# A change to a kernel

A Trainium2 kernel in Tile for eight cores. Each change is traced through the code before it is run; then its result is given, and at the end why.

## The inputs

From the reference program:

~~~python
kernel_name = 'mk_xattn_ffn_d1_seqx_r4_d2e700'
~~~

The reference program's inputs, by name, type and shape, before any split over the cores:

~~~text
x: bfloat16 [4, 512, 256]
ctx_1024: bfloat16 [4, 64, 256]
L0_xattn_Wq: bfloat16 [256, 256]
L0_xattn_bq: bfloat16 [256]
L0_xattn_Wk: bfloat16 [256, 256]
L0_xattn_bk: bfloat16 [256]
L0_xattn_Wv: bfloat16 [256, 256]
L0_xattn_bv: bfloat16 [256]
L0_xattn_We: bfloat16 [256, 256]
L0_xattn_be: bfloat16 [256]
L0_ffn_router_w: bfloat16 [256, 8]
L0_ffn_router_b: bfloat16 [8]
L0_ffn_expert_up: bfloat16 [8, 1024, 256]
L0_ffn_expert_down: bfloat16 [8, 256, 1024]
~~~

## The kernel

This version passes the check below.

~~~python
import contextlib
from concourse import mybir
from concourse import bass
ACT = mybir.ActivationFunctionType
ALU = mybir.AluOpType
AX = mybir.AxisListType
ET = mybir.EngineType
BF = mybir.dt.bfloat16
F32 = mybir.dt.float32
I32 = mybir.dt.int32
U32 = mybir.dt.uint32
def input_shard_spec():
    return {
        "x": (("core_a", "core_b"), "hbm", None),
        "ctx_1024": (("core_a", "core_b"), None, None),
        "L0_ffn_expert_up": (None, ("core_a", "core_b", "hbm"), None),
        "L0_ffn_expert_down": (None, None, ("core_a", "core_b", "hbm")),
    }
def kernel(tc, ins, outs):
    nc = tc.nc
    x = ins["x"]
    ctx = ins["ctx_1024"]
    pre = "L0_xattn_"
    out = outs[0]
    NE = 8
    with contextlib.ExitStack() as es:
        cp = es.enter_context(tc.sbuf_pool(name="consts", bufs=1))
        wp = es.enter_context(tc.sbuf_pool(name="weights", bufs=1))
        sp = es.enter_context(tc.sbuf_pool(name="work", bufs=1))
        hp = es.enter_context(tc.sbuf_pool(name="hid", bufs=5))
        pS = es.enter_context(tc.psum_pool(name="pS", bufs=2))
        pO = es.enter_context(tc.psum_pool(name="pO", bufs=1))
        pB = es.enter_context(tc.psum_pool(name="pB", bufs=2))
        es.enter_context(tc.manual_schedule(engines={ET.PE, ET.Activation, ET.DVE, ET.Pool, ET.SP}))
        def ps_s(shape, dt, name):
            return pS.tile(shape, dt, name=name, tag="s")
        def ps_o(i, shape, dt, name):
            return pO.tile(shape, dt, name=name, tag=f"o{i}")
        def ps_b(shape, dt, name):
            return pB.tile(shape, dt, name=name, tag="b")
        xt = sp.tile([128, 2, 256], BF, name="xt")
        ctx_sb = sp.tile([64, 256], BF, name="ctx_sb")
        wq = wp.tile([128, 2, 256], BF, name="wq")
        wk = wp.tile([128, 2, 256], BF, name="wk")
        wv = wp.tile([128, 2, 256], BF, name="wv")
        we = wp.tile([128, 2, 256], BF, name="we")
        rw = wp.tile([128, 2, 8], BF, name="rw")
        bqb = cp.tile([128, 256], BF, name="bqb")
        bkb = cp.tile([128, 256], BF, name="bkb")
        bvb = cp.tile([128, 256], BF, name="bvb")
        beb = cp.tile([128, 256], BF, name="beb")
        rbb = cp.tile([128, 8], BF, name="rbb")
        def wview(n):
            return ins[n][:, :].rearrange("(k p) d -> p k d", p=128)
        def bview(n, w):
            return ins[n][:].rearrange("(o d) -> o d", o=1).to_broadcast([128, w])
        nc.scalar.preload_act_table_set("natural_log_exp_and_others")
        up_nat = wp.tile([128, NE, 256], BF, name="up_nat")
        dn_nat = wp.tile([128, 2, NE, 128], BF, name="dn_nat")
        nc.sync.dma_start(out=xt[:], in_=x[0].rearrange("(t p) d -> p t d", p=128))
        nc.scalar.dma_start(out=ctx_sb[:], in_=ctx[0])
        nc.sync.dma_start(out=wq[:], in_=wview(pre + "Wq"))
        nc.scalar.dma_start(out=wk[:], in_=wview(pre + "Wk"))
        nc.sync.dma_start(out=up_nat[:], in_=ins["L0_ffn_expert_up"][:, :, :].rearrange("e f d -> f e d"))
        nc.scalar.dma_start(out=bkb[:], in_=bview(pre + "bk", 256))
        nc.scalar.dma_start(out=bqb[:], in_=bview(pre + "bq", 256))
        nc.sync.dma_start(out=wv[:], in_=wview(pre + "Wv"))
        nc.sync.dma_start(out=bvb[:], in_=bview(pre + "bv", 256))
        for k in range(2):
            nc.sync.dma_start(out=dn_nat[:, k], in_=ins["L0_ffn_expert_down"][:, k * 128:(k + 1) * 128, :].rearrange("e p f -> p e f"))
        nc.sync.dma_start(out=rw[:], in_=ins["L0_ffn_router_w"][:, :].rearrange("(k p) e -> p k e", p=128))
        nc.sync.dma_start(out=rbb[:], in_=bview("L0_ffn_router_b", 8))
        nc.sync.dma_start(out=we[:], in_=wview(pre + "We"))
        nc.sync.dma_start(out=beb[:], in_=bview(pre + "be", 256))
        ident = cp.tile([128, 128], BF, name="ident")
        tri = cp.tile([128, 128], BF, name="tri")
        ones = cp.tile([128, 128], BF, name="ones")
        one0 = cp.tile([128, 256], BF, name="one0")
        zer = cp.tile([128, 512], BF, name="zer")
        mask = cp.tile([128, 8], BF, name="mask")
        sel = cp.tile([128, 4, 2, 64], BF, name="sel")
        iota256 = cp.tile([128, 256], BF, name="iota256")
        iota512 = cp.tile([128, 512], mybir.dt.int16, name="iota512")
        outTs = sp.tile([128, 2, 768], BF, name="outTs")
        iota8 = cp.tile([128, 8], F32, name="iota8")
        eps = cp.tile([128, 1], F32, name="eps")
        zero8 = cp.tile([128, 8], F32, name="zero8")
        vbd = sp.tile([128, 8, 2, 17], BF, name="vbd")
        negm = sp.tile([128, 2, 2, 128], BF, name="negm")
        nc.vector.memset(eps[:], 1e-5)
        nc.vector.memset(one0[:], 0.0)
        nc.vector.memset(one0[0:1, :], 1.0)
        nc.vector.memset(vbd[:], 0.0)
        nc.vector.memset(vbd[0:64, :, 0, 16:17], 1.0)
        nc.vector.memset(vbd[64:128, :, 1, 16:17], 1.0)
        nc.vector.memset(negm[:], 0.0)
        nc.vector.memset(zero8[:], 0.0)
        nc.gpsimd.memset(ones[:], 1.0)
        nc.gpsimd.affine_select(out=ident[:], in_=ones[:], compare_op=ALU.is_equal, fill=0.0, base=0, pattern=[[-1, 128]], channel_multiplier=1)
        nc.gpsimd.memset(mask[:], 0.25)
        nc.gpsimd.affine_select(out=mask[:], in_=mask[:], compare_op=ALU.is_ge, fill=0.0, base=0, pattern=[[-16, 8]], channel_multiplier=1)
        nc.gpsimd.affine_select(out=mask[:], in_=mask[:], compare_op=ALU.is_ge, fill=0.0, base=15, pattern=[[16, 8]], channel_multiplier=-1)
        nc.gpsimd.memset(sel[:], 1.0)
        nc.gpsimd.affine_select(out=sel[:], in_=sel[:], compare_op=ALU.is_equal, fill=0.0, base=0, pattern=[[-2, 4], [-1, 2], [0, 64]], channel_multiplier=1)
        nc.gpsimd.affine_select(out=tri[:], in_=ones[:], compare_op=ALU.is_ge, fill=0.0, base=0, pattern=[[1, 128]], channel_multiplier=-1)
        nc.gpsimd.iota(iota8[:], pattern=[[1, 8]], base=0, channel_multiplier=0, allow_small_or_imprecise_dtypes=True)
        nc.gpsimd.iota(iota256[:], pattern=[[1, 256]], base=1, channel_multiplier=0, allow_small_or_imprecise_dtypes=True)
        every = sp.tile([128, 2, 8, 256], BF, name="every")
        up_groups = [(0, 2), (2, 4), (4, 6), (6, 8)]
        dn_groups = [(0, 2), (2, 4), (4, 6), (6, 7), (7, 8)]
        up_own = [wp.tile([128, 2, 2, 128], BF, name=f"up_own{g}") for g in range(4)]
        dn_own = [wp.tile([128, 2, 256], BF, name=f"dn_own{g}") for g in range(4)]
        up_all = [wp.tile([128, 8, (b - a) * 256], BF, name=f"up_all{g}") for g, (a, b) in enumerate(up_groups)]
        dn_all = [wp.tile([128, 8, (b - a) * 256], BF, name=f"dn_all{g}") for g, (a, b) in enumerate(dn_groups)]
        cc = es.enter_context(tc.collective(
            replica_groups=[list(range(8))], sems=11,
            shared_outs=[t_[:] for t_ in up_all] + [t_[:] for t_ in dn_all] + [every[:]]))
        sem_i = [0]
        def bcast(dst, src):
            cs = cc.sems[sem_i[0]]
            sem_i[0] += 1
            inc = cc.remote_dma_broadcast_einops(dst, src, remote_sem=cs, repeat="R p f -> S p R f")
            cc.wait_inc(cs, inc, acquire=[dst])
        def send_up(g):
            tp = ps_s([128, 2, 2, 128], BF, f"tp_up{g}")
            for k in range(2):
                for e in range(2):
                    nc.tensor.transpose(tp[:, k, e, :], up_nat[:, 2 * g + e, k * 128:(k + 1) * 128], ident[:])
            nc.scalar.copy(up_own[g][:], tp[:])
            bcast(up_all[g][:], up_own[g][:].rearrange("p k e f -> p (k e f)"))
        def send_dn(g):
            tp = ps_s([128, 2, 256], BF, f"tp_dn{g}")
            for e in range(2):
                for k in range(2):
                    nc.tensor.transpose(tp[:, e, k * 128:(k + 1) * 128], dn_nat[:, k, 2 * g + e, :], ident[:])
            nc.scalar.copy(dn_own[g][:], tp[:])
            if g < 3:
                bcast(dn_all[g][:], dn_own[g][:].rearrange("p e d -> p (e d)"))
            else:
                for e in range(2):
                    bcast(dn_all[3 + e][:], dn_own[g][:, e, :])
        def up_w(e, k, f):
            return up_all[e // 2][:, f, (k * 2 + e % 2) * 128:(k * 2 + e % 2 + 1) * 128]
        def dn_w(e, f, d):
            for g, (a, b) in enumerate(dn_groups):
                if a <= e < b:
                    return dn_all[g][:, f, (e - a) * 256 + d * 128:(e - a) * 256 + (d + 1) * 128]
        warm_ps = ps_o(1, [128, 512], F32, "warm")
        def warm(n):
            for r in range(n):
                nc.tensor.matmul(warm_ps[:, 0:128], ones[:], ones[:], start=True, stop=True)
        warm(19)
        ctxT = sp.tile([128, 2, 2, 64], BF, name="ctxT")
        tpc = ps_s([128, 2, 64], BF, "tp_ctx")
        for k in range(2):
            nc.tensor.transpose(tpc[:, k, :], ctx_sb[:, k * 128:(k + 1) * 128], ident[0:64, 0:64])
        nc.scalar.copy(ctxT[:], tpc[:].unsqueeze(2).to_broadcast([128, 2, 2, 64]))
        warm(8)
        def ln_stats(srcs, tag):
            st = sp.tile([128, 2, 6], F32, name=f"st_{tag}")
            mv = sp.tile([128, 2, 2], F32, name=f"mv_{tag}")
            rs = sp.tile([128, 2], F32, name=f"rs_{tag}")
            for t in range(2):
                nc.vector.bn_stats(out=st[:, t, :], in_=srcs[t])
                nc.vector.bn_aggr(out=mv[:, t, :], in_=st[:, t, :])
                nc.scalar.activation(rs[:, t:t + 1], mv[:, t, 1:2], ACT.Ln, bias=eps[:])
                nc.scalar.activation(rs[:, t:t + 1], rs[:, t:t + 1], ACT.Exp, scale=-0.5)
            return mv, rs
        xn = sp.tile([128, 2, 256], BF, name="xn")
        xnT = sp.tile([128, 2, 2, 128], BF, name="xnT")
        qT = sp.tile([128, 2, 2, 128], BF, name="qT")
        mv1, rs1 = ln_stats([xt[:, t, :] for t in range(2)], "a")
        kps = ps_s([128, 2, 64], F32, "kps")
        for m in range(2):
            for k in range(2):
                nc.tensor.matmul(kps[:, m, :], wk[:, k, m * 128:(m + 1) * 128], ctxT[:, k, 0, :], start=(m == 0 and k == 0), stop=False, skip_group_check=True)
        for t in range(2):
            nc.vector.tensor_scalar(out=xn[:, t, :], in0=xt[:, t, :], scalar1=mv1[:, t, 0:1], scalar2=rs1[:, t:t + 1], op0=ALU.subtract, op1=ALU.mult)
            tp = ps_b([128, 2, 128], BF, "tp_x")
            for k in range(2):
                nc.tensor.transpose(tp[:, k, :], xn[:, t, k * 128:(k + 1) * 128], ident[:])
            nc.scalar.copy(xnT[:, t], tp[:])
            if t == 0:
                for m in range(2):
                    nc.tensor.matmul(kps[:, m, :], bkb[:, m * 128:(m + 1) * 128], one0[:, 0:64], start=False, stop=True, skip_group_check=True)
        kbd = [sp.tile([128, 8, 64], BF, name=f"kbd{m}") for m in range(2)]
        for m in range(2):
            nc.vector.tensor_tensor(
                out=kbd[m][:], in0=kps[:, m, :].unsqueeze(1).to_broadcast([128, 8, 64]),
                in1=mask[:].unsqueeze(2).to_broadcast([128, 8, 64]), op=ALU.mult)
        qps = [ps_o(t, [128, 2, 128], F32, f"qps{t}") for t in range(2)]
        for t in range(2):
            for m in range(2):
                for k in range(2):
                    nc.tensor.matmul(qps[t][:, m, :], wq[:, k, m * 128:(m + 1) * 128], xnT[:, t, k, :], start=(m == 0 and k == 0), stop=False, skip_group_check=True)
            for m in range(2):
                nc.tensor.matmul(qps[t][:, m, :], bqb[:, m * 128:(m + 1) * 128], one0[:, 0:128], start=False, stop=True, skip_group_check=True)
            nc.scalar.copy(qT[:, :, t, :], qps[t][:])
        send_up(0)
        nmT = sp.tile([128, 2, 256], BF, name="nmT")
        STs = []
        def scores(g, t):
            S = ps_s([128, 8, 64], F32, f"S{g}{t}") if g == 0 else ps_o(t, [128, 8, 64], F32, f"S{g}{t}")
            nc.tensor.matmul(S[:].rearrange("p h s -> p (h s)"), qT[:, g, t, :], kbd[g][:].rearrange("p h s -> p (h s)"), start=True, stop=True)
            nc.vector.tensor_reduce(out=negm[:, t, g, 0:8], in_=S[:], axis=AX.X, op=ALU.max, negate=True)
        def st_first(g):
            ST = ps_b([128, 4, 256], F32, f"ST{g}")
            for jj in range(4):
                nc.tensor.matmul(ST[:, jj, :], kbd[g][:, 2 * jj:2 * jj + 2, :].rearrange("p h s -> p (h s)"),
                                 qT[:, g].rearrange("p t n -> p (t n)"), start=(jj % 2 == 0), stop=False, skip_group_check=True)
            STs.append(ST)
        def nm_transpose(g):
            tp = ps_s([128, 2, 128], BF, f"tp_m{g}")
            for t in range(2):
                nc.tensor.transpose(tp[:, t, :], negm[:, t, g, :], ident[:])
            if g == 0:
                nc.scalar.copy(nmT[:, g, :], tp[:].rearrange("p t n -> p (t n)"))
            else:
                nc.vector.tensor_copy(out=nmT[:, g, :], in_=tp[:].rearrange("p t n -> p (t n)"))
        eT = sp.tile([128, 8, 256], BF, name="eT")
        def st_second(g):
            for jj in range(4):
                nc.tensor.matmul(STs[g][:, jj, :], sel[:, jj].rearrange("p c s -> p (c s)"), nmT[:, g, :],
                                 start=False, stop=True, skip_group_check=True)
        def st_exp(g):
            for hf in range(2):
                nc.scalar.activation(eT[:, g * 4 + hf * 2:g * 4 + hf * 2 + 2, :], STs[g][:, hf * 2:hf * 2 + 2, :], ACT.Exp)
        vps = ps_b([128, 256], F32, "vps")
        for k in range(2):
            nc.tensor.matmul(vps[:], ctxT[:, k].rearrange("p c s -> p (c s)"), wv[:, k, :], start=(k == 0), stop=False)
        nc.tensor.matmul(vps[:], one0[:, 0:128], bvb[:], start=False, stop=True)
        scores(0, 0)
        scores(0, 1)
        for c in range(2):
            nc.scalar.copy(vbd[c * 64:(c + 1) * 64, :, c, 0:16],
                           vps[c * 64:(c + 1) * 64, :].rearrange("p (j c d) -> p j c d", c=2, d=16)[:, :, c, :])
        scores(1, 0)
        scores(1, 1)
        st_first(0)
        nm_transpose(0)
        st_first(1)
        st_second(0)
        st_exp(0)
        nc.gpsimd.iota(iota512[:], pattern=[[1, 512]], base=0, channel_multiplier=0, allow_small_or_imprecise_dtypes=True)
        nc.gpsimd.memset(zer[:], 0.0)
        nc.gpsimd.memset(outTs[:, :, 0:512], 0.0)
        nm_transpose(1)
        st_second(1)
        st_exp(1)
        send_dn(0)
        csum = ps_s([128, 8], F32, "csum")
        for k in range(2):
            nc.tensor.matmul(csum[:], ones[:], rw[:, k, :], start=(k == 0), stop=(k == 1))
        rwc = sp.tile([128, 2, 8], F32, name="rwc")
        rwh = sp.tile([128, 2, 8], BF, name="rwh")
        rwl = sp.tile([128, 2, 8], BF, name="rwl")
        nc.vector.scalar_tensor_tensor(out=rwc[:], in0=csum[:].unsqueeze(1).to_broadcast([128, 2, 8]), scalar=-1.0 / 256.0, in1=rw[:], op0=ALU.mult, op1=ALU.add)
        nc.vector.tensor_copy(out=rwh[:], in_=rwc[:])
        nc.vector.tensor_tensor(out=rwl[:], in0=rwc[:], in1=rwh[:], op=ALU.subtract)
        x2 = sp.tile([128, 2, 256], F32, name="x2")
        x2b = sp.tile([128, 2, 256], BF, name="x2b")
        xn2 = sp.tile([128, 2, 256], BF, name="xn2")
        x2T = sp.tile([128, 2, 2, 128], BF, name="x2T")
        oTs = sp.tile([128, 2, 2, 128], BF, name="oTs")
        def attn_av(g, t):
            ops = ps_o(t, [128, 4, 2, 17], F32, f"ops{g}{t}")
            for jj in range(4):
                j = g * 4 + jj
                nc.tensor.matmul(ops[:, jj].rearrange("p c d -> p (c d)"), eT[:, j, t * 128:(t + 1) * 128],
                                 vbd[:, j].rearrange("p c d -> p (c d)"), start=(jj == 0), stop=True, skip_group_check=True)
            rc = sp.tile([128, 8], F32, name=f"rc{g}{t}")
            o = sp.tile([128, 8, 16], BF, name=f"o{g}{t}")
            opv = ops[:].rearrange("p j c d -> p (j c) d")
            nc.vector.reciprocal(rc[:], opv[:, :, 16])
            nc.vector.tensor_tensor(out=o[:], in0=opv[:, :, 0:16], in1=rc[:].unsqueeze(2).to_broadcast([128, 8, 16]), op=ALU.mult)
            return o
        def attn_ot(g, t, o):
            tp = ps_s([128, 128], BF, f"tp_o{g}{t}")
            nc.tensor.transpose(tp[:], o[:].rearrange("p h d -> p (h d)"), ident[:])
            if g == 0 or t == 1:
                nc.vector.tensor_copy(out=oTs[:, g, t, :], in_=tp[:])
            else:
                nc.scalar.copy(oTs[:, g, t, :], tp[:])
        def attn_we(g, t):
            nc.tensor.matmul(aps[:, t, 0:256], oTs[:, g, t, :], we[:, g, :], start=False, stop=(g == 1), skip_group_check=True)
        send_up(1)
        o00 = attn_av(0, 0)
        o01 = attn_av(0, 1)
        attn_ot(0, 0, o00)
        attn_ot(0, 1, o01)
        aps = ps_b([128, 2, 512], F32, "aps")
        for t in range(2):
            nc.tensor.matmul(aps[:, t, 0:256], ident[:], xt[:, t, :], start=True, stop=False, skip_group_check=True)
            nc.tensor.matmul(aps[:, t, 0:256], one0[:, 0:128], beb[:], start=False, stop=False, skip_group_check=True)
        send_dn(1)
        attn_we(0, 0)
        attn_we(0, 1)
        o10 = attn_av(1, 0)
        o11 = attn_av(1, 1)
        attn_ot(1, 0, o10)
        attn_ot(1, 1, o11)
        attn_we(1, 0)
        attn_we(1, 1)
        send_up(2)
        oT_ps = [None, None]
        def zero_oT(i):
            oT_ps[i] = ps_o(i, [128, 2, 256], F32, f"oT_ps{i}")
            nc.tensor.matmul(oT_ps[i][:].rearrange("p d n -> p (d n)"), zer[:, 0:128], zer[:], start=True, stop=True)
        def rezero(i, n):
            for r in range(n):
                nc.tensor.matmul(oT_ps[i][:, r % 2, :], zer[:, 0:128], zer[:, 0:256], start=True, stop=True)
        zero_oT(1)
        for t in range(2):
            nc.scalar.copy(x2b[:, t, :], aps[:, t, 0:256])
        mv2, rs2 = ln_stats([aps[:, t, 0:256] for t in range(2)], "b")
        for t in range(2):
            tp = ps_s([128, 2, 128], BF, "tp_x2")
            for k in range(2):
                nc.tensor.transpose(tp[:, k, :], x2b[:, t, k * 128:(k + 1) * 128], ident[:])
            nc.vector.tensor_copy(out=x2T[:, t], in_=tp[:])
        send_dn(2)
        rezero(1, 2)
        lps = ps_o(0, [128, 2, 8], F32, "lps")
        for t in range(2):
            for k in range(2):
                for w_ in (rwh, rwl):
                    nc.tensor.matmul(lps[:, t, :], x2T[:, t, k, :], w_[:, k, :], start=(t == 0 and k == 0 and w_ is rwh), stop=(k == 1 and w_ is rwl), skip_group_check=True)
        lg = sp.tile([128, 2, 8], F32, name="lg")
        for t in range(2):
            nc.vector.scalar_tensor_tensor(out=lg[:, t, :], in0=lps[:, t, :], scalar=rs2[:, t:t + 1], in1=rbb[:], op0=ALU.mult, op1=ALU.add)
        nb2 = sp.tile([128, 2], F32, name="nb2")
        mx = sp.tile([128, 2, 8], F32, name="mx")
        mi = sp.tile([128, 2, 8], U32, name="mi")
        for t in range(2):
            nc.vector.max(out=mx[:, t, :], in_=lg[:, t, :])
        for t in range(2):
            nc.vector.max_index(out=mi[:, t, :], in_max=mx[:, t, :], in_values=lg[:, t, :])
        nmx = sp.tile([128, 2], F32, name="nmx")
        send_up(3)
        zero_oT(0)
        oh = sp.tile([128, 2, 2, 8], F32, name="oh")
        nc.vector.tensor_tensor(out=oh[:].rearrange("p t k e -> p t k e"),
                                in0=iota8[:].unsqueeze(1).unsqueeze(1).to_broadcast([128, 2, 2, 8]),
                                in1=mi[:, :, 0:2].unsqueeze(3).to_broadcast([128, 2, 2, 8]), op=ALU.is_equal)
        M = sp.tile([128, 2, 8], BF, name="M")
        nc.vector.tensor_tensor(out=M[:], in0=oh[:, :, 0, :], in1=oh[:, :, 1, :], op=ALU.add)
        nc.vector.tensor_scalar(out=nmx[:], in0=mx[:, :, 0], scalar1=-1.0, scalar2=None, op0=ALU.mult)
        nc.vector.scalar_tensor_tensor(out=nb2[:], in0=mv2[:, :, 0], scalar=-1.0, in1=rs2[:], op0=ALU.mult, op1=ALU.mult)
        ex = sp.tile([128, 2, 8], F32, name="ex")
        for t in range(2):
            nc.scalar.activation(ex[:, t, :], mx[:, t, :], ACT.Exp, bias=nmx[:, t:t + 1])
        for t in range(2):
            nc.scalar.activation(xn2[:, t, :], aps[:, t, 0:256], ACT.Identity, bias=nb2[:, t:t + 1], scale=rs2[:, t:t + 1])
        nc.scalar.preload_act_table(ACT.Gelu)
        rps = ps_s([128, 3, 8], F32, "rps")
        nc.tensor.matmul(rps[:, 2, :], ones[:], M[:, 0, :], start=True, stop=False, skip_group_check=True)
        nc.tensor.matmul(rps[:, 2, :], ones[:], M[:, 1, :], start=False, stop=True, skip_group_check=True)
        nc.tensor.matmul(rps[:, 0, :], tri[:], M[:, 0, :], start=False, stop=True, skip_group_check=True)
        nc.tensor.matmul(rps[:, 1, :], tri[:], M[:, 1, :], start=False, stop=False, skip_group_check=True)
        nc.tensor.matmul(rps[:, 1, :], ones[:], M[:, 0, :], start=False, stop=True, skip_group_check=True)
        cnt = sp.tile([128, 8], I32, name="cnt")
        ofi = sp.tile([128, 8], I32, name="ofi")
        nc.vector.tensor_scalar(out=cnt[:], in0=rps[:, 2, :], scalar1=1.0, scalar2=None, op0=ALU.max)
        rk = sp.tile([128, 2, 8], F32, name="rk")
        nc.vector.tensor_tensor(out=rk[:], in0=rps[:, 0:2, :], in1=M[:], op=ALU.mult)
        P = sp.tile([128, 2, NE, 256], BF, name="P")
        send_dn(3)
        def build_P(e, eng):
            for t in range(2):
                eng.tensor_scalar(out=P[:, t, e, :], in0=iota256[:], scalar1=rk[:, t, e:e + 1], scalar2=None, op0=ALU.is_equal)
        build_P(0, nc.vector)
        why = "counts are at least 1 and at most 256 by construction"
        _, cnt_pe = nc.values_load_multi_w_load_instructions(cnt[0:1, :], engines=[ET.PE], min_val=1, max_val=256, skip_runtime_bounds_check_because=why)
        _, cnt_ac = nc.values_load_multi_w_load_instructions(cnt[0:1, :], engines=[ET.Activation], min_val=1, max_val=256, skip_runtime_bounds_check_because=why)
        incl = sp.tile([128, 8], F32, name="incl")
        offs = sp.tile([128, 8], F32, name="offs")
        cf = sp.tile([128, 8], F32, name="cf")
        nc.vector.tensor_copy(out=cf[:], in_=rps[:, 2, :])
        build_P(1, nc.vector)
        nc.vector.tensor_tensor_scan(out=incl[:], data0=cf[:], data1=zero8[:], initial=0.0, op0=ALU.add, op1=ALU.add)
        build_P(2, nc.vector)
        nc.vector.tensor_tensor(out=offs[:], in0=incl[:], in1=cf[:], op=ALU.subtract)
        nc.vector.memset(offs[:, NE - 1:NE], 512.0)
        sm = sp.tile([128, 2], F32, name="sm")
        wt = sp.tile([128, 2, 2], F32, name="wt")
        nc.vector.tensor_reduce(out=sm[:], in_=ex[:], axis=AX.X, op=ALU.add)
        nc.vector.tensor_copy(out=ofi[:], in_=offs[:])
        nc.vector.reciprocal(sm[:], sm[:])
        posm = sp.tile([128, 2, 8], F32, name="posm")
        nc.vector.scalar_tensor_tensor(out=posm[:], in0=rk[:], scalar=-1.0, in1=offs[:].unsqueeze(1).to_broadcast([128, 2, 8]), op0=ALU.add, op1=ALU.add)
        nc.vector.tensor_tensor(out=wt[:], in0=ex[:, :, 0:2], in1=sm[:].unsqueeze(2).to_broadcast([128, 2, 2]), op=ALU.mult)
        pos = sp.tile([128, 2, 2], F32, name="pos")
        pj = sp.tile([128, 2, 2, 8], F32, name="pj")
        nc.vector.tensor_tensor(out=pj[:], in0=oh[:], in1=posm[:].unsqueeze(2).to_broadcast([128, 2, 2, 8]), op=ALU.mult)
        nc.vector.tensor_reduce(out=pos[:], in_=pj[:], axis=AX.X, op=ALU.add)
        w7k = sp.tile([128, 2, 2], F32, name="w7k")
        w7 = sp.tile([128, 2], F32, name="w7")
        nc.vector.tensor_tensor(out=w7k[:], in0=wt[:], in1=oh[:, :, :, NE - 1], op=ALU.mult)
        nc.vector.tensor_reduce(out=w7[:], in_=w7k[:], axis=AX.X, op=ALU.add)
        why = "offsets are partial sums of counts that total 512"
        _, off_dv = nc.values_load_multi_w_load_instructions(ofi[0:1, :], engines=[ET.DVE], min_val=0, max_val=512, skip_runtime_bounds_check_because=why)
        off_ac = []
        def load_off_ac():
            off_ac.extend(nc.values_load_multi_w_load_instructions(ofi[0:1, :], engines=[ET.Activation], min_val=0, max_val=512, skip_runtime_bounds_check_because=why)[1])
        Pw2 = sp.tile([128, 2, 2, 512], BF, name="Pw2")
        Pw = sp.tile([128, 2, 512], BF, name="Pw")
        Pw7 = sp.tile([128, 2, 256], BF, name="Pw7")
        PwT = sp.tile([128, 6, 256], BF, name="PwT")
        pe_sr, ac2, ac4 = {}, {}, {}
        xg, hid = {}, {}
        def gather(e):
            pe_sr[e] = nc.tensor.shape_register(e)
            nc.tensor.move_shape([pe_sr[e]], [[(1, cnt_pe[e])]])
            ac2[e] = nc.scalar.shape_register(2 * e)
            ac4[e] = nc.scalar.shape_register(2 * e + 1)
            nc.scalar.move_shape([ac2[e], ac4[e]], [[(1, cnt_ac[e]), (256, 2)], [(1, cnt_ac[e]), (256, 4)]])
            gps = ps_s([128, 2, 256], F32, "gps")
            for d in range(2):
                for t in range(2):
                    nc.tensor.matmul(gps[:, d, :].shape_from_register(pe_sr[e]), xn2[:, t, d * 128:(d + 1) * 128],
                                     P[:, t, e, :].shape_from_register(pe_sr[e]), start=(t == 0), stop=(t == 1))
            xg[e] = sp.tile([128, 2, 256], BF, name=f"xg{e}")
            nc.scalar.activation(xg[e][:].shape_from_register(ac2[e]), gps[:].shape_from_register(ac2[e]), ACT.Copy)
            hid[e] = hp.tile([128, 8, 256], BF, name="h")
        def up(e, hf):
            ups = ps_b([128, 4, 256], F32, "ups")
            for f4 in range(4):
                f = hf * 4 + f4
                for k in range(2):
                    nc.tensor.matmul(ups[:, f4, :].shape_from_register(pe_sr[e]), up_w(e, k, f),
                                     xg[e][:, k, :].shape_from_register(pe_sr[e]), start=(k == 0), stop=(k == 1))
            nc.scalar.activation(hid[e][:, hf * 4:hf * 4 + 4, :].shape_from_register(ac4[e]), ups[:].shape_from_register(ac4[e]), ACT.Gelu)
        def down(e, hf):
            o_ = oT_ps[e % 2]
            for d in range(2):
                for f in range(hf * 4, hf * 4 + 4):
                    nc.tensor.matmul(o_[:, d, :].shape_from_register(pe_sr[e]), dn_w(e, f, d),
                                     hid[e][:, f, :].shape_from_register(pe_sr[e]), start=(f == 0 and d == 0), stop=(f == 7), skip_group_check=True)
            if hf == 1:
                if e == 6:
                    nc.vector.tensor_copy(out=outTs[:, 0, bass.ds(off_dv[e], 256)], in_=o_[:, 0, :])
                    nc.scalar.copy(outTs[:, 1, bass.ds(off_ac[e], 256)], o_[:, 1, :])
                elif e % 2 == 0 or e == 5:
                    nc.vector.tensor_copy(out=outTs[:, :, bass.ds(off_dv[e], 256)], in_=o_[:])
                else:
                    nc.scalar.copy(outTs[:, :, bass.ds(off_ac[e], 256)], o_[:])
        def pw_build(t):
            for k in range(2):
                nc.vector.tensor_scalar(out=Pw2[:, t, k, :], in0=iota512[:], scalar1=pos[:, t, k:k + 1], scalar2=wt[:, t, k:k + 1], op0=ALU.is_equal, op1=ALU.mult)
            nc.vector.tensor_tensor(out=Pw[:, t, :], in0=Pw2[:, t, 0, :], in1=Pw2[:, t, 1, :], op=ALU.add)
        def pw7_build():
            for t in range(2):
                nc.vector.tensor_scalar(out=Pw7[:, t, :], in0=iota256[:], scalar1=rk[:, t, 7:8], scalar2=w7[:, t:t + 1], op0=ALU.is_equal, op1=ALU.mult)
        def pw_transpose(s2):
            tp = ps_s([128, 2, 256], BF, "tp_p")
            for s in range(2):
                for t in range(2):
                    nc.tensor.transpose(tp[:, s, t * 128:(t + 1) * 128], Pw[:, t, (s2 * 2 + s) * 128:(s2 * 2 + s + 1) * 128], ident[:])
            nc.vector.tensor_copy(out=PwT[:, s2 * 2:s2 * 2 + 2, :], in_=tp[:])
        def pw7_transpose():
            tp = ps_s([128, 2, 256], BF, "tp_p7")
            for s in range(2):
                for t in range(2):
                    nc.tensor.transpose(tp[:, s, t * 128:(t + 1) * 128], Pw7[:, t, s * 128:(s + 1) * 128], ident[:])
            nc.vector.tensor_copy(out=PwT[:, 4:6, :], in_=tp[:])
        for e in range(3, 8):
            build_P(e, nc.vector)
        gather(0)
        nc.scalar.copy(x2[:], aps[:, :, 0:256])
        gather(1)
        up(0, 0)
        up(0, 1)
        load_off_ac()
        gather(2)
        for e in range(4):
            up(e + 1, 0)
            down(e, 0)
            up(e + 1, 1)
            down(e, 1)
            gather(e + 3)
            if e in (1, 2):
                pw_build(e - 1)
        up(5, 0)
        up(5, 1)
        gather(7)
        up(6, 0)
        up(6, 1)
        down(4, 0)
        down(4, 1)
        pw7_build()
        pw_transpose(0)
        pw_transpose(1)
        down(5, 0)
        down(5, 1)
        down(6, 0)
        down(6, 1)
        up(7, 0)
        up(7, 1)
        pw7_transpose()
        oS = sp.tile([128, 6, 256], BF, name="oS")
        yps = [ps_o(1 - t, [128, 256], F32, f"yps{t}") for t in range(2)]
        def combine(s, t, last):
            nc.tensor.matmul(yps[t][:], PwT[:, s, t * 128:(t + 1) * 128], oS[:, s, :], start=(s == 0), stop=last)
        for s2 in range(2):
            tp = ps_s([128, 2, 256], BF, "tp_s")
            for s in range(2):
                for d in range(2):
                    nc.tensor.transpose(tp[:, s, d * 128:(d + 1) * 128], outTs[:, d, (s2 * 2 + s) * 128:(s2 * 2 + s + 1) * 128], ident[:])
            if s2 == 0:
                nc.vector.tensor_copy(out=oS[:, 0:2, :], in_=tp[:])
            else:
                nc.scalar.copy(oS[:, 2:4, :], tp[:])
        oT7 = ps_b([128, 2, 512], F32, "oT7")
        for d in range(2):
            nc.tensor.matmul(oT7[:, d, 0:256], zer[:, 0:128], zer[:, 0:256], start=True, stop=False, skip_group_check=True)
        o7 = sp.tile([128, 2, 256], BF, name="o7")
        for d in range(2):
            for f in range(8):
                nc.tensor.matmul(oT7[:, d, 0:256].shape_from_register(pe_sr[7]), dn_w(7, f, d),
                                 hid[7][:, f, :].shape_from_register(pe_sr[7]), start=False, stop=(f == 7), skip_group_check=True)
        for s in range(4):
            for t in range(2):
                combine(s, t, False)
        nc.vector.tensor_copy(out=o7[:, 0, :], in_=oT7[:, 0, 0:256])
        nc.scalar.copy(o7[:, 1, :], oT7[:, 1, 0:256])
        tp7 = ps_b([128, 2, 1024], BF, "tp_7")
        for s in range(2):
            for d in range(2):
                nc.tensor.transpose(tp7[:, s, d * 128:(d + 1) * 128], o7[:, d, s * 128:(s + 1) * 128], ident[:])
        nc.vector.tensor_copy(out=oS[:, 4, :], in_=tp7[:, 0, 0:256])
        nc.scalar.copy(oS[:, 5, :], tp7[:, 1, 0:256])
        yo = sp.tile([128, 2, 256], BF, name="yo")
        for t in range(2):
            combine(4, t, False)
        for t in range(2):
            combine(5, t, True)
            nc.vector.tensor_tensor(out=yo[:, t, :], in0=yps[t][:], in1=x2[:, t, :], op=ALU.add)
        of = out[:, :, :].rearrange("b l d -> (b l) d").rearrange("(r t p) d -> t p r d", r=8, p=128)
        for t in range(2):
            bcast(every[:, t], yo[:, t, :])
        for t in range(2):
            nc.sync.dma_start(out=of[t], in_=every[:, t])
~~~

## The check

Each version is built for the chip and then run in the instruction-level simulator with its race detector on. The run must end, and the outputs must be finite and agree with the reference within bounds. A version can fail by a data race, a semaphore race, a deadlock, NaN or inf, wrong values, a read of memory that it has not written, or a refusal by the build. The simulator fills memory that was never written with NaN and refuses most reads of bytes that still belong to an earlier tile. Tile gives a tile its slot at its first write; tiles of one tag take their slots in the order in which the code first writes them, while other ready work may be reordered; a deadlock over slots is found when the kernel is built. The race detector takes semaphore waits and drains, with what follows from them, as order. Queue order serves between TensorE's matmuls and transposes, except in the row-tile case below; on another engine it does not order a compute instruction's write after an earlier compute instruction's read, whatever the distance. It also counts as data races, when nothing orders them, two engines on one PSUM bank and 32-partition quadrant, reads included; two matmuls from different row tiles of one tiling mode into one bank and quadrant; and two Pool instructions in which different Q7 cores both read or both write the same 16 partitions, the cores being counted from each operand's start partition. A wait on an engine's compute instruction covers its earlier compute instructions. Most reads of SBUF or PSUM bytes last written under another tensor's name are refused, padding included.

## Change 1, to the kernel above

~~~diff
--- before.py
+++ after.py
@@ -14,7 +14,7 @@
         "x": (("core_a", "core_b"), "hbm", None),
         "ctx_1024": (("core_a", "core_b"), None, None),
         "L0_ffn_expert_up": (None, ("core_a", "core_b", "hbm"), None),
-        "L0_ffn_expert_down": (None, None, ("core_a", "core_b", "hbm")),
+        "L0_ffn_expert_down": (None, ("core_a", "core_b", "hbm"), None),
     }
 def kernel(tc, ins, outs):
     nc = tc.nc
@@ -56,18 +56,17 @@
             return ins[n][:].rearrange("(o d) -> o d", o=1).to_broadcast([128, w])
         nc.scalar.preload_act_table_set("natural_log_exp_and_others")
         up_nat = wp.tile([128, NE, 256], BF, name="up_nat")
-        dn_nat = wp.tile([128, 2, NE, 128], BF, name="dn_nat")
+        dn_nat = wp.tile([128, 2, 1024], BF, name="dn_nat")
         nc.sync.dma_start(out=xt[:], in_=x[0].rearrange("(t p) d -> p t d", p=128))
         nc.scalar.dma_start(out=ctx_sb[:], in_=ctx[0])
         nc.sync.dma_start(out=wq[:], in_=wview(pre + "Wq"))
         nc.scalar.dma_start(out=wk[:], in_=wview(pre + "Wk"))
+        nc.sync.dma_start(out=bqb[:], in_=bview(pre + "bq", 256))
+        nc.scalar.dma_start(out=bkb[:], in_=bview(pre + "bk", 256))
         nc.sync.dma_start(out=up_nat[:], in_=ins["L0_ffn_expert_up"][:, :, :].rearrange("e f d -> f e d"))
-        nc.scalar.dma_start(out=bkb[:], in_=bview(pre + "bk", 256))
-        nc.scalar.dma_start(out=bqb[:], in_=bview(pre + "bq", 256))
         nc.sync.dma_start(out=wv[:], in_=wview(pre + "Wv"))
         nc.sync.dma_start(out=bvb[:], in_=bview(pre + "bv", 256))
-        for k in range(2):
-            nc.sync.dma_start(out=dn_nat[:, k], in_=ins["L0_ffn_expert_down"][:, k * 128:(k + 1) * 128, :].rearrange("e p f -> p e f"))
+        nc.sync.dma_start(out=dn_nat[:], in_=ins["L0_ffn_expert_down"][:, :, :].rearrange("e d f -> (e d) f").rearrange("(g p) f -> p g f", p=128))
         nc.sync.dma_start(out=rw[:], in_=ins["L0_ffn_router_w"][:, :].rearrange("(k p) e -> p k e", p=128))
         nc.sync.dma_start(out=rbb[:], in_=bview("L0_ffn_router_b", 8))
         nc.sync.dma_start(out=we[:], in_=wview(pre + "We"))
@@ -109,7 +108,7 @@
         up_groups = [(0, 2), (2, 4), (4, 6), (6, 8)]
         dn_groups = [(0, 2), (2, 4), (4, 6), (6, 7), (7, 8)]
         up_own = [wp.tile([128, 2, 2, 128], BF, name=f"up_own{g}") for g in range(4)]
-        dn_own = [wp.tile([128, 2, 256], BF, name=f"dn_own{g}") for g in range(4)]
+        dn_own = [wp.tile([128, 2, 8, 32], BF, name=f"dn_own{g}") for g in range(4)]
         up_all = [wp.tile([128, 8, (b - a) * 256], BF, name=f"up_all{g}") for g, (a, b) in enumerate(up_groups)]
         dn_all = [wp.tile([128, 8, (b - a) * 256], BF, name=f"dn_all{g}") for g, (a, b) in enumerate(dn_groups)]
         cc = es.enter_context(tc.collective(
@@ -121,30 +120,32 @@
             sem_i[0] += 1
             inc = cc.remote_dma_broadcast_einops(dst, src, remote_sem=cs, repeat="R p f -> S p R f")
             cc.wait_inc(cs, inc, acquire=[dst])
-        def send_up(g):
+        def send_up(g, ev=nc.scalar.copy):
             tp = ps_s([128, 2, 2, 128], BF, f"tp_up{g}")
             for k in range(2):
                 for e in range(2):
                     nc.tensor.transpose(tp[:, k, e, :], up_nat[:, 2 * g + e, k * 128:(k + 1) * 128], ident[:])
-            nc.scalar.copy(up_own[g][:], tp[:])
+            ev(up_own[g][:], tp[:])
             bcast(up_all[g][:], up_own[g][:].rearrange("p k e f -> p (k e f)"))
+        dn_ps = {}
+        def dn_transpose(q):
+            tp = ps_s([128, 8, 4, 32], BF, f"tp_dn{q}")
+            for j in range(8):
+                nc.tensor.transpose(tp[:, j].rearrange("p e d -> p (e d)"), dn_nat[:, q, j * 128:(j + 1) * 128], ident[:])
+            for i in range(2):
+                nc.scalar.copy(dn_own[2 * q + i][:], tp[:, :, 2 * i:2 * i + 2, :].rearrange("p j e d -> p e j d"))
         def send_dn(g):
-            tp = ps_s([128, 2, 256], BF, f"tp_dn{g}")
-            for e in range(2):
-                for k in range(2):
-                    nc.tensor.transpose(tp[:, e, k * 128:(k + 1) * 128], dn_nat[:, k, 2 * g + e, :], ident[:])
-            nc.scalar.copy(dn_own[g][:], tp[:])
             if g < 3:
-                bcast(dn_all[g][:], dn_own[g][:].rearrange("p e d -> p (e d)"))
+                bcast(dn_all[g][:], dn_own[g][:].rearrange("p e j d -> p (e j d)"))
             else:
                 for e in range(2):
-                    bcast(dn_all[3 + e][:], dn_own[g][:, e, :])
+                    bcast(dn_all[3 + e][:], dn_own[g][:, e].rearrange("p j d -> p (j d)"))
         def up_w(e, k, f):
             return up_all[e // 2][:, f, (k * 2 + e % 2) * 128:(k * 2 + e % 2 + 1) * 128]
         def dn_w(e, f, d):
             for g, (a, b) in enumerate(dn_groups):
                 if a <= e < b:
-                    return dn_all[g][:, f, (e - a) * 256 + d * 128:(e - a) * 256 + (d + 1) * 128]
+                    return dn_all[g][:, d * 4:d * 4 + 4, (e - a) * 256 + f * 32:(e - a) * 256 + f * 32 + 32]
         warm_ps = ps_o(1, [128, 512], F32, "warm")
         def warm(n):
             for r in range(n):
@@ -180,7 +181,7 @@
             for k in range(2):
                 nc.tensor.transpose(tp[:, k, :], xn[:, t, k * 128:(k + 1) * 128], ident[:])
             nc.scalar.copy(xnT[:, t], tp[:])
-            if t == 0:
+            if t == 1:
                 for m in range(2):
                     nc.tensor.matmul(kps[:, m, :], bkb[:, m * 128:(m + 1) * 128], one0[:, 0:64], start=False, stop=True, skip_group_check=True)
         kbd = [sp.tile([128, 8, 64], BF, name=f"kbd{m}") for m in range(2)]
@@ -237,17 +238,19 @@
         scores(1, 0)
         scores(1, 1)
         st_first(0)
+        dn_transpose(0)
+        send_dn(0)
         nm_transpose(0)
         st_first(1)
         st_second(0)
         st_exp(0)
+        send_up(1, nc.vector.tensor_copy)
         nc.gpsimd.iota(iota512[:], pattern=[[1, 512]], base=0, channel_multiplier=0, allow_small_or_imprecise_dtypes=True)
         nc.gpsimd.memset(zer[:], 0.0)
         nc.gpsimd.memset(outTs[:, :, 0:512], 0.0)
         nm_transpose(1)
         st_second(1)
         st_exp(1)
-        send_dn(0)
         csum = ps_s([128, 8], F32, "csum")
         for k in range(2):
             nc.tensor.matmul(csum[:], ones[:], rw[:, k, :], start=(k == 0), stop=(k == 1))
@@ -262,15 +265,18 @@
         xn2 = sp.tile([128, 2, 256], BF, name="xn2")
         x2T = sp.tile([128, 2, 2, 128], BF, name="x2T")
         oTs = sp.tile([128, 2, 2, 128], BF, name="oTs")
+        ops_t = {}
         def attn_av(g, t):
-            ops = ps_o(t, [128, 4, 2, 17], F32, f"ops{g}{t}")
+            if t == 0:
+                ops_t[g] = ps_o(0, [128, 2, 4, 2, 17], F32, f"ops{g}")
+            ops = ops_t[g][:, t]
             for jj in range(4):
                 j = g * 4 + jj
                 nc.tensor.matmul(ops[:, jj].rearrange("p c d -> p (c d)"), eT[:, j, t * 128:(t + 1) * 128],
-                                 vbd[:, j].rearrange("p c d -> p (c d)"), start=(jj == 0), stop=True, skip_group_check=True)
+                                 vbd[:, j].rearrange("p c d -> p (c d)"), start=(jj == 0 and t == 0), stop=True, skip_group_check=True)
             rc = sp.tile([128, 8], F32, name=f"rc{g}{t}")
             o = sp.tile([128, 8, 16], BF, name=f"o{g}{t}")
-            opv = ops[:].rearrange("p j c d -> p (j c) d")
+            opv = ops.rearrange("p j c d -> p (j c) d")
             nc.vector.reciprocal(rc[:], opv[:, :, 16])
             nc.vector.tensor_tensor(out=o[:], in0=opv[:, :, 0:16], in1=rc[:].unsqueeze(2).to_broadcast([128, 8, 16]), op=ALU.mult)
             return o
@@ -282,17 +288,19 @@
             else:
                 nc.scalar.copy(oTs[:, g, t, :], tp[:])
         def attn_we(g, t):
-            nc.tensor.matmul(aps[:, t, 0:256], oTs[:, g, t, :], we[:, g, :], start=False, stop=(g == 1), skip_group_check=True)
-        send_up(1)
+            nc.tensor.matmul(aps[t][:], oTs[:, g, t, :], we[:, g, :], start=False, stop=(g == 1), skip_group_check=True)
+        send_dn(1)
+        send_up(2, nc.vector.tensor_copy)
         o00 = attn_av(0, 0)
         o01 = attn_av(0, 1)
+        dn_transpose(1)
+        send_dn(2)
         attn_ot(0, 0, o00)
         attn_ot(0, 1, o01)
-        aps = ps_b([128, 2, 512], F32, "aps")
-        for t in range(2):
-            nc.tensor.matmul(aps[:, t, 0:256], ident[:], xt[:, t, :], start=True, stop=False, skip_group_check=True)
-            nc.tensor.matmul(aps[:, t, 0:256], one0[:, 0:128], beb[:], start=False, stop=False, skip_group_check=True)
-        send_dn(1)
+        aps = [ps_b([128, 256], F32, "aps0"), ps_o(1, [128, 256], F32, "aps1")]
+        for t in range(2):
+            nc.tensor.matmul(aps[t][:], ident[:], xt[:, t, :], start=True, stop=False, skip_group_check=True)
+            nc.tensor.matmul(aps[t][:], one0[:, 0:128], beb[:], start=False, stop=False, skip_group_check=True)
         attn_we(0, 0)
         attn_we(0, 1)
         o10 = attn_av(1, 0)
@@ -301,7 +309,6 @@
         attn_ot(1, 1, o11)
         attn_we(1, 0)
         attn_we(1, 1)
-        send_up(2)
         oT_ps = [None, None]
         def zero_oT(i):
             oT_ps[i] = ps_o(i, [128, 2, 256], F32, f"oT_ps{i}")
@@ -309,26 +316,37 @@
         def rezero(i, n):
             for r in range(n):
                 nc.tensor.matmul(oT_ps[i][:, r % 2, :], zer[:, 0:128], zer[:, 0:256], start=True, stop=True)
-        zero_oT(1)
-        for t in range(2):
-            nc.scalar.copy(x2b[:, t, :], aps[:, t, 0:256])
-        mv2, rs2 = ln_stats([aps[:, t, 0:256] for t in range(2)], "b")
-        for t in range(2):
+        st2 = sp.tile([128, 2, 6], F32, name="st2")
+        mv2 = sp.tile([128, 2, 2], F32, name="mv2")
+        rs2 = sp.tile([128, 2], F32, name="rs2")
+        zero_oT(0)
+        rezero(0, 4)
+        nc.vector.bn_stats(out=st2[:, 0, :], in_=aps[0][:])
+        nc.scalar.copy(x2b[:, 0, :], aps[0][:])
+        nc.scalar.copy(x2b[:, 1, :], aps[1][:])
+        nc.vector.bn_aggr(out=mv2[:, 0, :], in_=st2[:, 0, :])
+        nc.vector.bn_stats(out=st2[:, 1, :], in_=aps[1][:])
+        nc.vector.bn_aggr(out=mv2[:, 1, :], in_=st2[:, 1, :])
+        for t in range(2):
+            nc.scalar.activation(rs2[:, t:t + 1], mv2[:, t, 1:2], ACT.Ln, bias=eps[:])
+            nc.scalar.activation(rs2[:, t:t + 1], rs2[:, t:t + 1], ACT.Exp, scale=-0.5)
             tp = ps_s([128, 2, 128], BF, "tp_x2")
             for k in range(2):
                 nc.tensor.transpose(tp[:, k, :], x2b[:, t, k * 128:(k + 1) * 128], ident[:])
             nc.vector.tensor_copy(out=x2T[:, t], in_=tp[:])
-        send_dn(2)
-        rezero(1, 2)
-        lps = ps_o(0, [128, 2, 8], F32, "lps")
+        def make_xn2(t):
+            nc.vector.tensor_scalar(out=xn2[:, t, :], in0=x2b[:, t, :], scalar1=mv2[:, t, 0:1], scalar2=rs2[:, t:t + 1], op0=ALU.subtract, op1=ALU.mult)
+        make_xn2(0)
+        lps = ps_s([128, 2, 8], F32, "lps")
         for t in range(2):
             for k in range(2):
                 for w_ in (rwh, rwl):
                     nc.tensor.matmul(lps[:, t, :], x2T[:, t, k, :], w_[:, k, :], start=(t == 0 and k == 0 and w_ is rwh), stop=(k == 1 and w_ is rwl), skip_group_check=True)
+        send_up(3)
+        send_dn(3)
         lg = sp.tile([128, 2, 8], F32, name="lg")
         for t in range(2):
             nc.vector.scalar_tensor_tensor(out=lg[:, t, :], in0=lps[:, t, :], scalar=rs2[:, t:t + 1], in1=rbb[:], op0=ALU.mult, op1=ALU.add)
-        nb2 = sp.tile([128, 2], F32, name="nb2")
         mx = sp.tile([128, 2, 8], F32, name="mx")
         mi = sp.tile([128, 2, 8], U32, name="mi")
         for t in range(2):
@@ -336,21 +354,18 @@
         for t in range(2):
             nc.vector.max_index(out=mi[:, t, :], in_max=mx[:, t, :], in_values=lg[:, t, :])
         nmx = sp.tile([128, 2], F32, name="nmx")
-        send_up(3)
-        zero_oT(0)
+        nc.vector.tensor_scalar(out=nmx[:], in0=mx[:, :, 0], scalar1=-1.0, scalar2=None, op0=ALU.mult)
+        rezero(0, 3)
         oh = sp.tile([128, 2, 2, 8], F32, name="oh")
         nc.vector.tensor_tensor(out=oh[:].rearrange("p t k e -> p t k e"),
                                 in0=iota8[:].unsqueeze(1).unsqueeze(1).to_broadcast([128, 2, 2, 8]),
                                 in1=mi[:, :, 0:2].unsqueeze(3).to_broadcast([128, 2, 2, 8]), op=ALU.is_equal)
         M = sp.tile([128, 2, 8], BF, name="M")
         nc.vector.tensor_tensor(out=M[:], in0=oh[:, :, 0, :], in1=oh[:, :, 1, :], op=ALU.add)
-        nc.vector.tensor_scalar(out=nmx[:], in0=mx[:, :, 0], scalar1=-1.0, scalar2=None, op0=ALU.mult)
-        nc.vector.scalar_tensor_tensor(out=nb2[:], in0=mv2[:, :, 0], scalar=-1.0, in1=rs2[:], op0=ALU.mult, op1=ALU.mult)
+        make_xn2(1)
         ex = sp.tile([128, 2, 8], F32, name="ex")
         for t in range(2):
             nc.scalar.activation(ex[:, t, :], mx[:, t, :], ACT.Exp, bias=nmx[:, t:t + 1])
-        for t in range(2):
-            nc.scalar.activation(xn2[:, t, :], aps[:, t, 0:256], ACT.Identity, bias=nb2[:, t:t + 1], scale=rs2[:, t:t + 1])
         nc.scalar.preload_act_table(ACT.Gelu)
         rps = ps_s([128, 3, 8], F32, "rps")
         nc.tensor.matmul(rps[:, 2, :], ones[:], M[:, 0, :], start=True, stop=False, skip_group_check=True)
@@ -364,7 +379,7 @@
         rk = sp.tile([128, 2, 8], F32, name="rk")
         nc.vector.tensor_tensor(out=rk[:], in0=rps[:, 0:2, :], in1=M[:], op=ALU.mult)
         P = sp.tile([128, 2, NE, 256], BF, name="P")
-        send_dn(3)
+        rezero(0, 2)
         def build_P(e, eng):
             for t in range(2):
                 eng.tensor_scalar(out=P[:, t, e, :], in0=iota256[:], scalar1=rk[:, t, e:e + 1], scalar2=None, op0=ALU.is_equal)
@@ -466,8 +481,10 @@
         for e in range(3, 8):
             build_P(e, nc.vector)
         gather(0)
-        nc.scalar.copy(x2[:], aps[:, :, 0:256])
+        for t in range(2):
+            nc.scalar.copy(x2[:, t, :], aps[t][:])
         gather(1)
+        zero_oT(1)
         up(0, 0)
         up(0, 1)
         load_off_ac()
~~~

### Trace

1. Hunks in order.
 - Shard spec: down is split on axis 1 instead of axis 2.
 - Loads: `dn_nat` becomes [128, 2, 1024], filled by one DMA; the `bqb` load moves to SP.
 - `dn_own` becomes [128, 2, 8, 32].
 - `send_up` gains `ev`; `dn_transpose(q)` is new; `send_dn` only broadcasts; `dn_w` returns a three-dim slice.
 - The `bkb` matmuls into `kps` move to t == 1.
 - The sends are re-placed.
 - `ops` becomes one tile per g in tag o0.
 - `aps` becomes two tiles, one in tag b and one in o1.
 - `ln_stats` for the second norm is unrolled; `xn2` comes from `x2b` on VectorE; `lps` moves to tag s; `nb2` goes.
 - `zero_oT(0)` comes early, `zero_oT(1)` late; rezeros are re-counted; `x2` is copied in two parts.

2. Shapes of the new down path. The old slice of 128 on the last axis and 256 rows give a full tensor of [8, 256, 1024], so the shard is [8, 32, 1024]. `"(e d) f"` gives 256 rows and `(g p)` splits them as g = e // 4, p = (e % 4) * 32 + d. `dn_nat` holds 2 * 1024 * 2 = 4096 bytes per partition, as before (2 * 8 * 128 * 2). The DMA's partition dim stands first on the SBUF side.

3. `dn_transpose(0)`. For j = 0, `dn_nat[:, 0, 0:128]` goes to `tp[:, 0]` with f inside block 0 on partitions and (e, d) on columns. j = 3 takes f 384..511 and j = 7 takes 896..1023. The tile is 8 * 4 * 32 * 2 = 2048 bytes, one bank, equal to the largest old tile of tag s. The copy for i = 1 takes e columns 2 and 3 in the order e, j, d, matching `dn_own[1]`, which holds experts 2 and 3. For q = 1, i = 1 the target is `dn_own[3]`, experts 6 and 7. Both copy sides have three free dims with equal counts, and ScalarE may read bf16 from PSUM. All eight transposes precede the copies.

4. Is `dn_w` the right matrix? `dn_all[g][:, R, (e j d)]` holds rank R's 32 output rows. `dn_w(0, 0, 0)` takes R = 0..3 and columns 0..31, so output row R * 32 + dd is 0..127 for f block 0. `dn_w(3, 5, 1)` has g = 1, a = 2: R = 4..7, columns 256 + 160 to 447, rows 128..255. `dn_w(7, 7, 1)` uses `dn_all[4]`, width 256, columns 224..255, ending exactly at the row's end. The contraction rows are f block f, which `hid[e][:, f]` must match.

5. Rank order now matters, as it did not when up and down shared one hidden permutation. Does rank R hold D rows 32R.. and hidden block R? The final store writes `every` rank r to `(r t p)` rows of a flattened (b, l), with b over core_a, core_b and l over hbm. Thus r runs as (core_a, core_b, hbm), the same tuple that splits up on F and now down on D. The orders agree.

6. Is a [128, 4, 32] stationary operand legal? The Trainium skill's SBUF page says an operand takes partitions from dim 0 and later dims are element steps along the partition, in a 4-D layout. Here the steps are 512 (or 256) and 1, inside the row, and the count is 128. Whether the builder's matmul takes an unmerged free pair on that side is not shown in the printed lines; nothing shown forbids it.

7. Broadcast semaphores. Calls: four ups, three dn of g < 3, two for g = 3, two at the end: 11, equal to `sems=11`. Each `bcast` takes the next one, on all cores in one order. `dn_own[0..1]` are written by `dn_transpose(0)` before `send_dn(0)` and `send_dn(1)`; `dn_own[2..3]` by `dn_transpose(1)` before `send_dn(2)` and `send_dn(3)`. Sources are written once, so no broadcast sees them overwritten.

8. `ev(up_own[g][:], tp[:])` with `nc.vector.tensor_copy` passes destination, then source, positionally; the language allows that order. A bf16 PSUM read to SBUF is legal.

9. `kps`. m = 0, k = 0 starts and clears the bank; the other columns overwrite. The bias adds with start=False, now after the second `xnT` transposes are issued. `kbd` reads follow in code. `bqb` and `bkb` each still have one writer.

10. `ops`. [128, 2, 4, 2, 17] fp32 is 1088 bytes, one bank. At t = 0, jj = 0, start clears the bits of all four quadrants. At t = 1 the columns begin at 136 with clear bits, so start=False overwrites. Could VectorE's `reciprocal` of t = 0 collide with TensorE writing t = 1 in the same bank? Tile serialises any same-bank pair of two engines within a tensor, so the matmul waits for both reads. `ops` is now an access pattern, and `(j c)` merges with steps 34 and 17.

11. Slots of tag s in code order, up to the first gps: tp_ctx, kps, tp_up0, S00, S01, tp_dn0, tp_m0, tp_up1, tp_m1, csum, tp_up2, tp_dn1, tp_o00, tp_o01, tp_o10, tp_o11, two tp_x2, lps, tp_up3, rps, gps. With two slots, is each predecessor's last reader written before the successor's first write? tp_dn0 needs S00: its reduce is earlier. tp_up2 needs tp_m1, copied earlier. tp_up3 needs the second tp_x2, copied in its loop. rps needs lps, and `lg` precedes it. The first gps needs tp_up3, the second rps, whose last read is the `cf` copy. No wait points backward, so no cycle.

12. Tags o and b. o0: qps0, S10, ops0, ops1, oT_ps0; `zero_oT(0)` follows the second `attn_av(1, 1)` read. o1: warm, qps1, S11, aps1, oT_ps1; `zero_oT(1)` follows the `x2[:, t, :]` copies, and `down(1, 0)` comes later. b: ST0, ST1, aps0, then ups; ST0's `st_exp(0)` precedes aps0, and the x2 copies precede `up(0, 1)`. PSUM stays 2 + 2 + 4 = 8 banks.

13. `aps`. Each tile is started by its ident matmul over 256 columns, then accumulated by `beb` and two `attn_we` calls. Nothing else writes these banks meanwhile. Remaining uses are all `aps[t][:]`; no old three-dim index is left. ScalarE's copy and VectorE's `bn_stats` of one tile get Tile's same-bank ordering.

14. The new norm. `st2`, `mv2` and `rs2` are written per t before use; `make_xn2(0)` follows both `rs2` values and `make_xn2(1)` precedes the gathers. (x - mean) * rstd equals the old Identity form, but from bf16 `x2b`: one extra rounding near 2^-9 relative, then bf16 again. Routing still uses `x2T` from `x2b` and fp32 statistics, so expert choice is unchanged. `nb2` has no reader left.

15. Rezeros of `oT_ps[0]` write zeros with start=True; r % 2 covers halves 0 and 1. `down(0, 0)` then starts with f == 0 and d == 0, clearing the bits. For expert 0, columns past the count stay zero under that tile's own name. `zer` is set on Pool earlier in code, and Tile orders it.

16. Weighing. No race, cycle or wrong index was found. The riskiest access is the three-dim stationary slice of `dn_all`; its contents are closed by `"p j e d -> p e j d"` together with `(r t p)`, and its form rests on the 4-D operand layout. Next is the shared `ops` bank, closed by Tile's same-bank ordering. The forecast is a pass, with a small chance of a builder refusal or a precision miss.

Verdict before the run: it passes the check (chance of passing: 85 in 100).

### Result

The version was refused by the build.

~~~text
AssertionError: matmul: the stationary operand (lhsT) lowers to [[4096, 128], [512, 4], [1, 32]], which must be a [K, M] pattern with exactly one free dimension (got 3 dims including the partition dim); slice or rearrange lhsT so its free dims merge (the compiler back end: "RHS AP can only have one free dimension")
~~~

## Trying a fix

The message refuses the stationary operand of a matmul: partition step 4096 is a row of 8 * 512 elements, `[512, 4]` walks four ranks, and `[1, 32]` walks one rank's output rows. The changed return line of `dn_w` makes this pattern. A rank's 32 rows are adjacent, but the next rank starts 512 elements on, so the two free dims cannot merge; step 6 left this open. The width-256 groups, used by `down` for expert 6 and by the `oT7` matmuls, fail alike, as 256 is not 32. For the two free dims to merge, a repair must make the rank step equal 32 times the row step. Storing each rank's share as (d e j) gives 16 and 512; single-expert shares as (d j) give 8 and 256. The broadcasts keep contiguous sources and their shapes, so reordering the copies from PSUM is enough.

~~~diff
--- before.py
+++ after.py
@@ -109,5 +109,5 @@
         dn_groups = [(0, 2), (2, 4), (4, 6), (6, 7), (7, 8)]
         up_own = [wp.tile([128, 2, 2, 128], BF, name=f"up_own{g}") for g in range(4)]
-        dn_own = [wp.tile([128, 2, 8, 32], BF, name=f"dn_own{g}") for g in range(4)]
+        dn_own = [wp.tile([128, 32, 2, 8] if g < 3 else [128, 2, 32, 8], BF, name=f"dn_own{g}") for g in range(4)]
         up_all = [wp.tile([128, 8, (b - a) * 256], BF, name=f"up_all{g}") for g, (a, b) in enumerate(up_groups)]
         dn_all = [wp.tile([128, 8, (b - a) * 256], BF, name=f"dn_all{g}") for g, (a, b) in enumerate(dn_groups)]
@@ -134,11 +134,12 @@
                 nc.tensor.transpose(tp[:, j].rearrange("p e d -> p (e d)"), dn_nat[:, q, j * 128:(j + 1) * 128], ident[:])
             for i in range(2):
-                nc.scalar.copy(dn_own[2 * q + i][:], tp[:, :, 2 * i:2 * i + 2, :].rearrange("p j e d -> p e j d"))
+                order = "p j e d -> p d e j" if 2 * q + i < 3 else "p j e d -> p e d j"
+                nc.scalar.copy(dn_own[2 * q + i][:], tp[:, :, 2 * i:2 * i + 2, :].rearrange(order))
         def send_dn(g):
             if g < 3:
-                bcast(dn_all[g][:], dn_own[g][:].rearrange("p e j d -> p (e j d)"))
+                bcast(dn_all[g][:], dn_own[g][:].rearrange("p d e j -> p (d e j)"))
             else:
                 for e in range(2):
-                    bcast(dn_all[3 + e][:], dn_own[g][:, e].rearrange("p j d -> p (j d)"))
+                    bcast(dn_all[3 + e][:], dn_own[g][:, e].rearrange("p d j -> p (d j)"))
         def up_w(e, k, f):
             return up_all[e // 2][:, f, (k * 2 + e % 2) * 128:(k * 2 + e % 2 + 1) * 128]
@@ -146,5 +147,6 @@
             for g, (a, b) in enumerate(dn_groups):
                 if a <= e < b:
-                    return dn_all[g][:, d * 4:d * 4 + 4, (e - a) * 256 + f * 32:(e - a) * 256 + f * 32 + 32]
+                    rows = dn_all[g][:].rearrange("p r c -> p (r c)").rearrange("p (m x) -> p m x", x=(b - a) * 8)
+                    return rows[:, d * 128:(d + 1) * 128, (e - a) * 8 + f]
         warm_ps = ps_o(1, [128, 512], F32, "warm")
         def warm(n):
~~~

Each slice now has 128 partitions and one free dim of 128 elements, step 16 or 8. Row m is R * 32 + dd, so `d * 128` selects the right output half, and the last index selects expert and hidden block. Tile sizes, broadcast shapes and the 11 semaphores stay the same. The new risks are the strided stationary read and the strided PSUM source of the copies; a later refusal or a race hidden by this build error is also possible. A pass is likely. Chance of passing: 85 in 100.

The patched version passed the check.

The run confirms that the build accepts the slices from `dn_w` with one free dim and that the outputs agree with the reference; the patched version was not run on a chip. The patch cures the fault and keeps the new split of the down weight. It gives up unit-step stationary reads, now of step 16 or 8. Only the combined patch was run, so no hunk is proven alone. The code shows no other place to mend.

## Why change 1 failed

The deciding rule comes from the message: lhsT must be a [K, M] pattern with exactly one free dimension. Splitting the down weight on its output axis had spread each block of 128 output columns over four ranks. Before the change the split was on the hidden axis, and `dn_w` took one rank `f` and a contiguous run of 128 columns, so the form could not break.

On a chip. The build refuses this version, so no program exists and nothing reaches a chip.

The trace in hindsight. Step 6 went wrong. It found the pattern, computed its steps and put the right question, then closed with "nothing shown forbids it", having leant on the 4-D operand layout. That layout is the general encoding of an operand. It does not say what a matmul accepts as its stationary side. Closing there treated the absence of a rule as permission, and step 16 carried it into the forecast as a small chance.

The printed code gave warning: every earlier lhsT has one free dim or is merged into one, as in `sel[:, jj].rearrange("p c s -> p (c s)")` and `kbd[g][:, 2 * jj:2 * jj + 2, :].rearrange("p h s -> p (h s)")`. With the share stored as (e j d) no such merge exists for `dn_w`. The patched version shows that the order inside each share decides this: with the output row outermost in each broadcast share, the steps run on from one rank to the next.

Step 12's lists leave out the two `tp_x` tiles, `vps`, `oT7` and `tp_7` in tag b and the `yps` tiles in o0 and o1; `aps0` still follows ST0 in its slot. The run showed no second fault.

To carry over. When a re-sharding changes how a weight is sliced for lhsT, write out the slice's steps and counts: in a matmul without a DoubleRow `perf_mode` the stationary operand needs one free dimension, so of two free dims longer than 1 the outer step must equal the inner count times the inner step.
